# Routing-score key preparation divided by expert across the routing periods, with ScalarE evictions and the GPSIMD second power moved later within each attention period

A Trainium2 kernel in raw Bass, reviewed for correctness before it was run.

## The reference

~~~python
import numpy as np
import jax
import jax.numpy as jnp
def _softmax(x, axis=-1):
    return jax.nn.softmax(x, axis=axis)
def _gelu(x):
    return jax.nn.gelu(x, approximate=True)
def _silu(x):
    return jax.nn.silu(x)
def _sigmoid(x):
    return jax.nn.sigmoid(x)
def _layernorm(x, axis=-1, eps=1e-05):
    m = jnp.mean(x, axis=axis, keepdims=True)
    v = jnp.var(x, axis=axis, keepdims=True)
    return (x - m) / jnp.sqrt(v + eps)
def _scatter_add(tgt, idx, src, axis=0):
    return tgt.at[idx].add(src)
def _segment_sum(src, seg, n):
    return jax.ops.segment_sum(src, seg, n)
kernel_name = 'mk_prb_d1_jaxref_r4_88d2cc'
def setup_inputs(seed: int=0):
    np.random.seed(seed)
    _w = jnp.asarray
    def _L0_attn_setup():
        import jax, jax.numpy as jnp
        import numpy as np
        NUM_HEADS = 16
        EPS = float(jnp.finfo(jnp.float32).eps)
        def rms_norm(x, w):
            ms = jnp.mean(x * x, axis=-1, keepdims=True)
            return x * jax.lax.rsqrt(ms + EPS) * w
        key = jax.random.key(seed)
        k = jax.random.split(key, 5)
        B, N, D = (4, 512, 256)
        Dh = D // NUM_HEADS
        return {'x': jax.random.normal(k[0], (B, N, D), dtype=jnp.float32), 'Wq': jax.random.normal(k[1], (D, D), dtype=jnp.float32) * 0.02, 'Wk': jax.random.normal(k[2], (D, D), dtype=jnp.float32) * 0.02, 'Wv': jax.random.normal(k[3], (D, D), dtype=jnp.float32) * 0.02, 'Wo': jax.random.normal(k[4], (D, D), dtype=jnp.float32) * 0.02, 'qn_w': jnp.ones((Dh,), dtype=jnp.float32), 'kn_w': jnp.ones((Dh,), dtype=jnp.float32)}
    _L0_attn_in = _L0_attn_setup()
    def _L0_ffn_setup():
        import jax, jax.numpy as jnp
        import numpy as np
        LN_EPS = 1e-05
        def layer_norm(x, g, b):
            mu = jnp.mean(x, axis=-1, keepdims=True)
            var = jnp.var(x, axis=-1, keepdims=True)
            return (x - mu) / jnp.sqrt(var + LN_EPS) * g + b
        def balanced_assignment(scores):
            T, E = scores.shape
            C = T // E
            taken = jnp.zeros((T,), dtype=bool)
            parts = []
            for e in range(E):
                s = jnp.where(taken, -jnp.inf, scores[:, e])
                _, idx = jax.lax.top_k(s, C)
                parts.append(idx)
                taken = taken.at[idx].set(True)
            return jnp.concatenate(parts)
        key = jax.random.key(seed)
        ks = jax.random.split(key, 4)
        B, S, D, F, E = (4, 512, 256, 1024, 8)
        return {'x': jax.random.normal(ks[0], (B, S, D), dtype=jnp.float32), 'centroids': jax.random.normal(ks[1], (E, D), dtype=jnp.float32) * 0.1, 'ln_g': jnp.ones((D,), dtype=jnp.float32), 'ln_b': jnp.zeros((D,), dtype=jnp.float32), 'w1': jax.random.normal(ks[2], (E, D, F), dtype=jnp.float32) * 0.02, 'b1': jnp.zeros((E, F), dtype=jnp.float32), 'w2': jax.random.normal(ks[3], (E, F, D), dtype=jnp.float32) * 0.02, 'b2': jnp.zeros((E, D), dtype=jnp.float32)}
    _L0_ffn_in = _L0_ffn_setup()
    _d = {'L0_attn_x': _L0_attn_in['x'], 'L0_attn_Wq': _L0_attn_in['Wq'], 'L0_attn_Wk': _L0_attn_in['Wk'], 'L0_attn_Wv': _L0_attn_in['Wv'], 'L0_attn_Wo': _L0_attn_in['Wo'], 'L0_attn_qn_w': _L0_attn_in['qn_w'], 'L0_attn_kn_w': _L0_attn_in['kn_w'], 'L0_ffn_centroids': _L0_ffn_in['centroids'], 'L0_ffn_ln_g': _L0_ffn_in['ln_g'], 'L0_ffn_ln_b': _L0_ffn_in['ln_b'], 'L0_ffn_w1': _L0_ffn_in['w1'], 'L0_ffn_b1': _L0_ffn_in['b1'], 'L0_ffn_w2': _L0_ffn_in['w2'], 'L0_ffn_b2': _L0_ffn_in['b2']}
    _x0 = _d['L0_attn_x']
    _d['L0_attn_x'] = jax.random.normal(jax.random.fold_in(jax.random.key(seed), 1), (16, 512, 256), dtype=_x0.dtype)
    del _x0
    return _d
def reference(L0_attn_x, L0_attn_Wq, L0_attn_Wk, L0_attn_Wv, L0_attn_Wo, L0_attn_qn_w, L0_attn_kn_w, L0_ffn_centroids, L0_ffn_ln_g, L0_ffn_ln_b, L0_ffn_w1, L0_ffn_b1, L0_ffn_w2, L0_ffn_b2):
    def _L0_attn_ref(x, Wq, Wk, Wv, Wo, qn_w, kn_w):
        import jax, jax.numpy as jnp
        import numpy as np
        NUM_HEADS = 16
        EPS = float(jnp.finfo(jnp.float32).eps)
        def rms_norm(x, w):
            ms = jnp.mean(x * x, axis=-1, keepdims=True)
            return x * jax.lax.rsqrt(ms + EPS) * w
        B, N, D = x.shape
        H = NUM_HEADS
        Dh = D // H
        scale = Dh ** (-0.5)
        def proj(W):
            return (x @ W.T).reshape(B, N, H, Dh).transpose(0, 2, 1, 3)
        q = rms_norm(proj(Wq), qn_w)
        k = rms_norm(proj(Wk), kn_w)
        v = proj(Wv)
        scores = jnp.einsum('bhnd,bhmd->bhnm', q, k) * scale
        attn = jax.nn.softmax(scores, axis=-1)
        out = jnp.einsum('bhnm,bhmd->bhnd', attn, v)
        out = out.transpose(0, 2, 1, 3).reshape(B, N, D)
        return out @ Wo.T
    def _L0_ffn_ref(x, centroids, ln_g, ln_b, w1, b1, w2, b2):
        import jax, jax.numpy as jnp
        import numpy as np
        LN_EPS = 1e-05
        def layer_norm(x, g, b):
            mu = jnp.mean(x, axis=-1, keepdims=True)
            var = jnp.var(x, axis=-1, keepdims=True)
            return (x - mu) / jnp.sqrt(var + LN_EPS) * g + b
        def balanced_assignment(scores):
            T, E = scores.shape
            C = T // E
            taken = jnp.zeros((T,), dtype=bool)
            parts = []
            for e in range(E):
                s = jnp.where(taken, -jnp.inf, scores[:, e])
                _, idx = jax.lax.top_k(s, C)
                parts.append(idx)
                taken = taken.at[idx].set(True)
            return jnp.concatenate(parts)
        D = x.shape[-1]
        feat = x.reshape(-1, D)
        T = feat.shape[0]
        E = centroids.shape[0]
        C = T // E
        norm = layer_norm(feat, ln_g, ln_b)
        scores = jax.lax.stop_gradient(norm @ centroids.T)
        sort_by_expert = balanced_assignment(scores)
        routed = feat[sort_by_expert].reshape(E, C, D)
        h = layer_norm(routed, ln_g, ln_b)
        h = jax.nn.gelu(jnp.einsum('ecd,edf->ecf', h, w1) + b1[:, None, :])
        h = jnp.einsum('ecf,efd->ecd', h, w2) + b2[:, None, :]
        out = routed + h
        inv = jnp.zeros((T,), dtype=jnp.int32).at[sort_by_expert].set(jnp.arange(T, dtype=jnp.int32))
        return out.reshape(T, D)[inv].reshape(x.shape)
    x = L0_attn_x
    xn = _layernorm(x, axis=-1)
    x = x + _L0_attn_ref(xn, L0_attn_Wq, L0_attn_Wk, L0_attn_Wv, L0_attn_Wo, L0_attn_qn_w, L0_attn_kn_w) + _L0_ffn_ref(xn, L0_ffn_centroids, L0_ffn_ln_g, L0_ffn_ln_b, L0_ffn_w1, L0_ffn_b1, L0_ffn_w2, L0_ffn_b2)
    return x
_drawn_inputs = setup_inputs
def setup_inputs(seed=0):
    import zlib
    import numpy as np
    out = dict(_drawn_inputs(seed))
    spreads = {'L0_attn_qn_w': (1.0, 0.6),
     'L0_attn_kn_w': (1.0, 0.6),
     'L0_ffn_ln_g': (1.0, 0.2),
     'L0_ffn_ln_b': (0.0, 0.8),
     'L0_ffn_b1': (0.0, 0.43),
     'L0_ffn_b2': (0.0, 0.1)}
    factors = {'L0_attn_Wq': 8.0, 'L0_attn_Wk': 8.0, 'L0_attn_Wv': 8.0, 'L0_attn_Wo': 8.0}
    for name, (base, spread) in spreads.items():
        noise = np.random.default_rng([zlib.crc32(name.encode()), seed]).standard_normal(out[name].shape)
        drawn = base * np.exp(spread * noise) if base else spread * noise
        out[name] = jnp.asarray(drawn.astype(out[name].dtype))
    for name, factor in factors.items():
        out[name] = (out[name] * factor).astype(out[name].dtype)
    return out
~~~

## The kernel before

This version passed the check below.

Parts that the change does not touch are left out, as marked.

~~~python
import numpy as np
import concourse.bass as bass
from concourse import mybir
from contextlib import ExitStack
F32 = mybir.dt.float32
F32R = mybir.dt.float32r
BF16 = mybir.dt.bfloat16
I32 = mybir.dt.int32
U32 = mybir.dt.uint32
ALU = mybir.AluOpType
ACT = mybir.ActivationFunctionType
AX = mybir.AxisListType
B, N, D = 16, 512, 256
H, DH = 16, 16
E, F = 8, 1024
T = B * N
C = T // E
P = 128
NT = T // P
CH = N // P
KD = D // P
NFC = F // P
LN_EPS = 1e-5
RMS_EPS = float(np.finfo(np.float32).eps)
LOWEST = float(np.finfo(np.float32).min)
SCALE = DH ** -0.5
SAFE_BOUND = 60.0
BITS = 3
CAND = 2 ** BITS - 1
LOW_BITS = 14
HIGH_STEPS = (32 - LOW_BITS) // BITS
LOW_STEPS = -(-LOW_BITS // BITS)
STEPS = HIGH_STEPS + LOW_STEPS
UNIT = 2.0 ** (LOW_BITS + 1)
START = -2.0 ** (31 - LOW_BITS) * UNIT
TAKEN = -2.0 ** 21 * UNIT
STEP = [UNIT * 2.0 ** (BITS * i) for i in reversed(range(HIGH_STEPS))] + [2.0 ** (BITS * i) for i in reversed(range(LOW_STEPS))]
PRODUCTS = ((0, 0), (0, 1), (1, 0))
HS = 32
PERIODS = 8
RING = 6
XRING = 10
XB = 3
VW = DH + 1
SCORE_FROM = 2
ROUTE = 32
ROUNDS = STEPS + 1
COLS = NT // PERIODS
HOT = 4
ORDER = ROUTE + (E - 1) * ROUNDS + 2
def build(nc, a, out):
    with ExitStack() as ctx:
        k = {}
        for name, shape, dt in (("ident", [P, P], F32), ("gain", [P, KD], F32), ("offset", [P, KD], F32),
                                ("order_rows", [P, NT], I32), ("eps_ln", [P, CH], F32), ("half", [P, 2 * CH], F32)):
            k[name] = ctx.enter_context(nc.sbuf_tensor(name, shape, dt))
        t, attention = attention_and_routing(nc, a, out, k, ctx)
# ... lines 58 to 73 left out
        with nc.Block() as block:
# ... lines 75 to 78 left out
            block.gpsimd(gpsimd_program)
def scored(at):
    if at == 2 * (B - SCORE_FROM):
        return B - 1
# ... lines 83 to 96 left out
def attention_and_routing(nc, a, out, k, ctx):
    x_batch = a["x"].rearrange("b (c p) d -> b p c d", p=P)
    out_batch = out.rearrange("(b c p) d -> b p c d", c=CH, p=P)
    parts_dram = nc.dram_tensor("parts", (2, 2, 2, P, N), F32, kind="Internal").ap()
    shift_dram = nc.dram_tensor("shifts", (2, 32, P), F32, kind="Internal").ap()
    def sb(name, shape, dt=F32):
        return ctx.enter_context(nc.sbuf_tensor(name, shape, dt))
    def sb2(name, shape, dt, later):
        with nc.sbuf_tensor(name, shape, dt) as first:
            pass
        return first, sb(f"{name}_{later[0]}", shape, later[1])
    def ps(name, shape):
        return ctx.enter_context(nc.psum_tensor(name, shape, F32))
    def sem(name):
        return ctx.enter_context(nc.semaphore(name))
# ... lines 112 to 118 left out
    flag_f = sb("flag_f", [1, 1])
    flag = sb("flag", [1, 1], I32)
    eps_rms = sb("eps_rms", [P, 1])
    cent = sb("cent", [P, KD, E])
    centg = sb("centg", [P, KD, 32])
    oc = sb("oc", [P, E])
    xb = [sb(f"xb{i}", [P, CH, D]) for i in range(XB)]
    st = [sb(f"st{i}", [P, CH, 6]) for i in range(2)]
    mv = [sb(f"mv{i}", [P, CH, 2]) for i in range(2)]
# ... lines 128 to 131 left out
    xT_w1 = [sb2(f"xT{2 + i}", [P, KD, N], F32, ("w1", F32R)) for i in range(4)]
    xT = [sb(f"xT{i}", [P, KD, N]) for i in range(XRING) if not 2 <= i < 6]
    xT[2:2] = [first for first, _ in xT_w1]
    sT = sb("sT", [P, CH, 32])
# ... lines 136 to 162 left out
    shf = sb("shf", [32, P])
    scores = sb("scores", [P, E, NT])
    tokens = sb("tokens", [P, NT])
    ones_h = sb("ones_h", [P, P], BF16)
# ... lines 167 to 180 left out
    tie = sb("tie", [P, NT])
    sel = sb("sel", [P, NT], BF16)
    taken = sb("taken", [P, NT])
    sel_last = sb("sel_last", [P, NT], BF16)
    rank_last = sb("rank_last", [P, NT])
    slot = sb("slot", [P, NT])
    slot_i = sb("slot_i", [P, NT], I32)
    slot_div = sb("slot_div", [P, NT], I32)
    slot_p = sb("slot_p", [P, NT])
    slot_t = sb("slot_t", [P, NT])
    iota = sb("iota", [P, P])
    S = [ps(f"S{i}", [P, 2, N]) for i in range(2)]
    pv = ps("pv", [P, N])
    W = [ps(f"W{i}", [P, N]) for i in range(2)]
    R = ps("R", [P, N])
    c_w = {n: sem(f"c_load_{n}") for n in "qkvo"}
    c_const, c_hi, c_lo, c_wq, c_flag, c_gain, c_offb, c_oc, c_ocs, c_dve, c_pool, c_below, c_pv = (
        sem(f"c_{n}") for n in ("const", "hi", "lo", "wq", "flag", "gain", "offb", "oc", "ocs", "dve", "pool", "below", "pv"))
    c_xh = [sem(f"c_xh{m}") for m in range(2)]
    c_x0, c_ssq, c_lg, c_rs = (sem(f"c_{n}") for n in ("x0", "ssq", "lg", "rs"))
    s_x = [sem(f"s_x{i}") for i in range(XB)]
    s_bn, s_mv, s_ve, s_rstd, s_v2, s_rstd2, s_xn, s_turn, s_xT, s_sc, s_sT, s_sm, s_score, s_xh, s_xl = (
        sem(f"s_{n}") for n in ("bn", "mv", "ve", "rstd", "v2", "rstd2", "xn", "turn", "xT", "sc", "sT", "sm", "score", "xh", "xl"))
    s_proj, s_raw, s_sq, s_ssq, s_lg, s_rs, s_rk, s_rsq, s_rq, s_full, s_hi, s_lo = (
        sem(f"s_{n}") for n in ("proj", "raw", "sq", "ssq", "lg", "rs", "rk", "rsq", "rq", "full", "hi", "lo"))
    s_part = {(n, part): sem(f"s_part_{n}_{part}") for n in "qk" for part in ("hi", "lo")}
    s_stack = [sem(f"s_stack{u}") for u in range(2)]
    s_vp, s_v, s_qk, s_exp, s_pv, s_oT, s_rden, s_otok, s_on, s_onh, s_onl, s_wo, s_ao = (
        sem(f"s_{n}") for n in ("vp", "v", "qk", "exp", "pv", "oT", "rden", "otok", "on", "onh", "onl", "wo", "ao"))
    s_out = [sem(f"s_out{i}") for i in range(2)]
    g_mm, g_red, g_neg, g_turn, g_shf, g_shh, g_shl, g_out, g_in = (
        sem(f"g_{n}") for n in ("mm", "red", "neg", "turn", "shf", "shh", "shl", "out", "in"))
    r_split, r_key, r_ge, r_pc, r_cnt, r_dg, r_best, r_ch, r_tie, r_sel, r_rank, r_place, r_last, r_eq, r_hot, r_tok, r_order, r_kept = (
        sem(f"r_{n}") for n in ("split", "key", "ge", "pc", "cnt", "dg", "best", "ch", "tie", "sel", "rank", "place", "last",
                                "eq", "hot", "tok", "order", "kept"))
    land = {n: xT[6 + i][:, 0, :].rearrange("p (d f) -> p d f", d=KD) for i, n in enumerate("qkvo")}
    offb = onf[:, 0:KD * P].rearrange("p (d f) -> p d f", d=KD)
    hot_p, hot_t = ([xT[8 + i // 2][:, i % 2, :].bitcast(BF16) if j == 0 else xT[6 + i // 2][:, i % 2, :].bitcast(BF16)
                     for i in range(HOT)] for j in range(2))
    hot_p, hot_t = ([h.rearrange("p (t q) -> p t q", t=COLS) for h in hs] for hs in (hot_p, hot_t))
    hot_e = [xb[0][:, i, :].bitcast(BF16).rearrange("p (t q) -> p t q", t=COLS) for i in range(2)]
    word = xb[0][:, 0:2, :].rearrange("p c d -> p (c d)").bitcast(I32)
    part = xb[1][:, 0:2, :].rearrange("p c d -> p (c d)").bitcast(I32)
    low = xb[2][:, 0:2, :].rearrange("p c d -> p (c d)").rearrange("p (e t) -> p e t", e=E)
    high_key, low_key = R[:, 5 * NT:6 * NT], R[:, 6 * NT:7 * NT]
    CONSTS = 8
    def load_x(e, m):
        if m >= XB:
            e.wait_ge(s_turn, 2 * (m - XB) + 2)
        e.dma_start(xb[m % XB][:, :, :], x_batch[m]).then_inc(s_x[m % XB], 16)
    def load_first_x(e, half):
        at = slice(2 * half, 2 * half + 2)
        e.dma_start(xb[0][:, at, :], x_batch[0][:, at, :]).then_inc((s_x[0], c_x0)[half], 16)
    def put_part(e, nb, u, n, part):
        i = "qk".index(n)
        done = 2 * (2 * nb + u) + (1 if n == "k" else 2)
        e.wait_ge(s_hi if part == "hi" else s_lo, done)
        if nb and part == "hi" and n == "k":
            e.wait_ge(s_stack[u], 192 * nb)
        e.dma_start(parts_dram[u, i, ("hi", "lo").index(part)],
                    (hi if part == "hi" else lo)[:, i, :].bitcast(F32)).then_inc(s_part[n, part], 16)
    def put_parts(e, nb, u):
        for n in "kq":
            put_part(e, nb, u, n, "hi")
            put_part(e, nb, u, n, "lo")
    def stack_rows(e, u, n, part, r):
        src = parts_dram[u, "qk".index(n), part].rearrange("(p e d) n -> e d p n", e=2, d=DH)
        for h in range(2):
            e.dma_start(stack[n][u][64 * h + DH * r:64 * h + DH * (r + 1), :, :].bitcast(F32),
                        src[h]).then_inc(s_stack[u], 16)
    def get_stack(e, nb, u):
        if nb:
            e.wait_ge(s_qk, HS * (nb - 1) + 16 * u + 16)
        half = 16 * (2 * nb + u + 1)
        e.wait_ge(s_part["k", "hi"], half)
        stack_rows(e, u, "k", 0, 0)
        stack_rows(e, u, "k", 0, 2)
        e.wait_ge(s_part["k", "lo"], half)
        stack_rows(e, u, "k", 1, 1)
        e.wait_ge(s_part["q", "hi"], half)
        stack_rows(e, u, "q", 0, 0)
        stack_rows(e, u, "q", 0, 1)
        e.wait_ge(s_part["q", "lo"], half)
        stack_rows(e, u, "q", 1, 2)
# ... lines 265 to 290 left out
    def sync_program(e, x):
        load_first_x(e, 0)
        for dst, src in ((k["ident"][:, :], a["ident"]), (cent[:, :, :], a["centroids"]),
                         (k["gain"][:, :], a["ln_g"]), (k["offset"][:, :], a["ln_b"]), (qk_row[:, :, :], a["qk_row"]),
                         (tokens[:, :], a["tokens"]), (cand[:, :, :], a["cand"]), (iota[:, :], a["iota"])):
            e.dma_start(dst, src).then_inc(c_const, 16)
        load_x(e, 1)
        e.dma_start(land["o"], a["wo"]).then_inc(c_w["o"], 16)
        load_x(e, 2)
        first_stack(e)
        e.wait_ge(c_flag, 2)
# ... lines 302 to 317 left out
    def turn_x(e, m, d):
# ... lines 319 to 324 left out
        for c in range(CH):
            ins = e.transpose(to[:, c * P:(c + 1) * P], xb[m % XB][:, c, d * P:(d + 1) * P], k["ident"][:, :])
        ins.then_inc(s_turn, 1)
    def score_x(e, m):
# ... lines 329 to 442 left out
    def tensor_program(e, x):
# ... lines 444 to 472 left out
        for b in range(B):
            nb = b + 1
            for kk in range(PERIODS):
# ... lines 476 to 485 left out
                if at:
                    weigh(e, 2 * at - 2)
                    weigh(e, 2 * at - 1)
                if scored(at - 3) is not None:
                    score_x(e, scored(at - 3))
                if at in range(ORDER + 1, ORDER + 5):
                    order_tensor(e, 2 * (at - ORDER) - 2)
# ... lines 493 to 505 left out
                if b and kk in (4, 5):
                    project_o(e, b - 1, kk - 4)
                if scored(at - 1) is not None:
                    turn_x(e, scored(at - 1), 0)
                if scored(at - 2) is not None:
                    turn_x(e, scored(at - 2), 1)
                ex, i = routed(at)
                if ex is not None and (ex < E - 1 or i == 0):
                    route_tensor(e, ex, i)
        weigh(e, 16 * B - 2)
# ... lines 516 to 524 left out
        project_o(e, B - 1, 1)
    def evict_xT(e, m, d):
        e.wait_ge(s_turn, 2 * m + d + 1)
        if m >= XRING:
# ... lines 529 to 551 left out
    def inverse_rms(e, nb, u):
# ... lines 553 to 560 left out
        e.activation(rs[u][:, :], lg[:, :], ACT.Exp, scale=-0.5).then_inc(s_rs, 1)
    def evict_o(e, b, i):
        e.wait_ge(s_wo, 2 * b + i + 1)
        if b:
            e.wait_ge(s_out[i], 16 * b)
        e.activation(ao[i][:, :, :].rearrange("p c d -> p (c d)"), W[i][:, :], ACT.Copy).then_inc(s_ao, 1)
    def put_out(e, b, i):
        e.wait_ge(s_ao, 2 * b + i + 1)
        e.dma_start(out_batch[b][:, 2 * i:2 * i + 2, :], ao[i][:, :, :]).then_inc(s_out[i], 16)
    def softmax(e, n):
        e.wait_ge(s_qk, n + 1)
        if n >= RING:
            e.wait_ge(s_pv, (n - RING) // 2 + 1)
        e.activation(prob[n % RING][:, :, :], S[n % 2][:, :, :], ACT.Exp).then_inc(s_exp, 1)
    def scalar_program(e, x):
        load_first_x(e, 1)
        for n in "kqv":
            e.dma_start(land[n], a[f"w{n}"]).then_inc(c_w[n], 16)
        e.preload_act_table_set("natural_log_exp_and_others")
        for n in "kqv":
            e.wait_ge(c_w[n], 16)
            e.activation(w[n][0][:, :, :], land[n], ACT.Copy).then_inc(c_hi, 1)
        round_first(e, 0)
        keep_first(e, 0)
        e.wait_ge(c_w["o"], 16)
        e.activation(w["o"][0][:, :, :], land["o"], ACT.Copy).then_inc(c_hi, 1)
        load_x(e, 3)
        first_square(e, 1)
        first_inverse_rms(e, 1)
        first_square(e, 0)
        first_inverse_rms(e, 0)
        first_round(e, 1)
        round_first(e, 1)
        first_round(e, 0)
        put_part(e, 0, 0, "q", "hi")
        put_part(e, 0, 0, "q", "lo")
        keep_first(e, 1)
        load_x(e, 4)
        inverse_rms(e, 0, 1)
        for b in range(B):
            nb = b + 1
            for kk in range(PERIODS):
                at = PERIODS * b + kk
                if scored(at - 2) is not None:
                    evict_xT(e, scored(at - 2), 0)
                if scored(at - 3) is not None:
                    evict_xT(e, scored(at - 3), 1)
                    if scored(at - 3) + XB < B:
                        load_x(e, scored(at - 3) + XB)
                if b and kk in (5, 6):
                    evict_o(e, b - 1, kk - 5)
                softmax(e, 4 * at)
                for u in range(2):
                    if nb < B and squares_at(nb, u) + 1 == at:
                        inverse_rms(e, nb, u)
                softmax(e, 4 * at + 1)
                if b and kk in (5, 6):
                    put_out(e, b - 1, kk - 5)
                softmax(e, 4 * at + 2)
                softmax(e, 4 * at + 3)
        x["first_gelus"](e)
        for i in range(2):
            evict_o(e, B - 1, i)
            put_out(e, B - 1, i)
    def moments(e, m):
        e.wait_ge(s_x[m % XB], 16 * (m // XB + 1))
        if m >= 2:
            e.wait_ge(s_mv, m - 1)
        for c in range(CH):
            if m == 0 and c == 2:
                e.wait_ge(c_x0, 16)
            ins = e.bn_stats(st[m % 2][:, c, :], xb[m % XB][:, c, :])
        ins.then_inc(s_bn, 1)
        e.wait_ge(s_bn, m + 1)
        for c in range(CH):
            ins = e.bn_aggr(mv[m % 2][:, c, :], st[m % 2][:, c, :])
        ins.then_inc(s_mv, 1)
        e.wait_ge(s_mv, m + 1)
        if m >= 2:
            e.wait_ge(s_rstd, m - 1)
        e.tensor_scalar(veps[m % 2][:, :], mv[m % 2][:, :, 1], LN_EPS, None, ALU.add).then_inc(s_ve, 1)
    def norm_x(e, m):
        e.wait_ge(s_rstd, m + 1)
        for c in range(CH):
            ins = e.tensor_scalar(xb[m % XB][:, c, :], xb[m % XB][:, c, :], mv[m % 2][:, c, 0:1], rstd[m % 2][:, c:c + 1],
                                  ALU.subtract, ALU.mult)
        ins.then_inc(s_xn, 1)
    def second_variance(e, m):
        i, n = m % 2, 3 * m
        if m >= 2:
            e.wait_ge(s_rstd2, m - 1)
        e.tensor_tensor(var2[i][:, :], rstd[i][:, :], rstd[i][:, :], ALU.mult).then_inc(s_v2, 1)
        e.wait_ge(s_v2, n + 1)
        e.tensor_tensor(var2[i][:, :], var2[i][:, :], mv[i][:, :, 1], ALU.mult).then_inc(s_v2, 1)
        e.wait_ge(s_v2, n + 2)
        e.tensor_scalar(var2[i][:, :], var2[i][:, :], LN_EPS, None, ALU.add).then_inc(s_v2, 1)
    def split_first(e, m):
        for d in range(KD):
            e.wait_ge(c_xh[m], d + 1)
# ... lines 660 to 670 left out
    def keep_score(e, m):
# ... lines 672 to 677 left out
        if m:
            e.wait_ge(s_score, m)
        e.tensor_tensor(sm[:, :, :], sT[:, :, 0:E], rstd2[m % 2][:, :].unsqueeze(2).broadcast_to([P, CH, E]),
                        ALU.mult).then_inc(s_sm, 1)
        e.wait_ge(s_sm, m + 1)
        e.tensor_tensor(scores[:, :, CH * m:CH * (m + 1)].rearrange("p e c -> p c e"), sm[:, :, :],
                        oc[:, :].unsqueeze(1).broadcast_to([P, CH, E]), ALU.add).then_inc(s_score, 1)
    def turn_raw(e, nb, i):
        u, n = i // 2, i % 2
# ... lines 687 to 698 left out
        if n == "k":
            e.wait_ge(s_rk, done + 1)
        else:
            e.wait_ge(s_rq, done + 1)
        if done:
            e.wait_ge(s_lo, 2 * (done - 1) + (1 if n == "k" else 2))
        i = "qk".index(n)
        e.transpose(full[:, i, :], raw[u][:, i, :]).then_inc(s_full, 1)
    def copy_v(e, nb, i):
        e.wait_ge(s_vp, 2 * nb + i + 1)
        if nb >= 2:
            e.wait_ge(s_pv, 16 * (nb - 1))
        e.tensor_copy(v[nb % 2][:, 2 * i:2 * i + 2, :, 0:DH],
                      W[i][:, :].rearrange("p (c h d) -> p c h d", c=2, h=H)).then_inc(s_v, 1)
    def denominators(e, b, q):
        n = 4 * b + q
        e.wait_ge(s_pv, 4 * n + 4)
        if n >= 2:
            e.wait_ge(s_otok, n - 1)
        e.transpose(oT[n % 2][:, :, :].rearrange("p r w -> p (r w)"), pv[:, :]).then_inc(s_oT, 1)
        e.wait_ge(s_oT, n + 1)
        e.reciprocal(rden[n % 2][:, :], oT[n % 2][:, :, DH]).then_inc(s_rden, 1)
    def turn_o(e, b, u):
        n = 2 * b + u
        e.wait_ge(s_otok, 2 * n + 2)
        if n:
            e.wait_ge(s_onl, n)
        e.transpose(onf[:, :], otok[:, :, :].rearrange("p r w -> p (r w)")).then_inc(s_on, 1)
    def shift_vector(e, n):
        for i in range(16):
            p, c = i // 4, i % 4
            e.wait_ge(g_mm, 16 * n + i + 1)
            e.tensor_reduce(mx[:, p, :, c], S[i % 2][:, :, :], AX.X, ALU.max).then_inc(g_red, 1)
        e.wait_ge(g_red, 16 * n + 16)
        e.tensor_scalar(mx[:, :, :, :], mx[:, :, :, :], -1.0, None, ALU.mult).then_inc(g_neg, 1)
        e.wait_ge(g_turn, n + 1)
        e.tensor_copy(shf[:, :], S[0][0:32, 0, 0:P]).then_inc(g_shf, 1)
        e.wait_ge(g_shf, n + 1)
        e.tensor_copy(sh[0][:, :], shf[:, :]).then_inc(g_shh, 1)
        e.wait_ge(g_shh, n + 1)
        e.tensor_tensor(sh[1][:, :], shf[:, :], sh[0][:, :].bitcast(F32), ALU.subtract).then_inc(g_shl, 1)
    def split_scores(e):
        words = scores[:, :, :].rearrange("p e t -> p (e t)")
        e.wait_ge(s_score, B)
        e.tensor_scalar(word, words.bitcast(I32), 31, 1, ALU.arith_shift_right, ALU.logical_shift_right).then_inc(r_split, 1)
        e.wait_ge(r_split, 1)
        e.tensor_tensor(word, word, words.bitcast(I32), ALU.bitwise_xor).then_inc(r_split, 1)
        e.wait_ge(r_split, 2)
        e.tensor_scalar(part, word, LOW_BITS, None, ALU.arith_shift_right).then_inc(r_split, 1)
        e.wait_ge(r_split, 3)
        e.tensor_scalar(words, part, UNIT, None, ALU.mult).then_inc(r_split, 1)
        e.tensor_scalar(word, word, 2 ** LOW_BITS - 1, None, ALU.bitwise_and).then_inc(r_split, 1)
        e.wait_ge(r_split, 5)
        e.tensor_copy(low[:, :, :].rearrange("p e t -> p (e t)"), word).then_inc(r_split, 1)
    def ask(e, ex, i):
        n = STEPS * ex + i
        if i == 0:
            if ex == 0:
                e.wait_ge(r_split, 6)
            else:
                e.wait_ge(r_sel, 2 * ex)
            e.scalar_tensor_tensor(high_key, taken[:, :], TAKEN, scores[:, ex, :], ALU.mult, ALU.add).then_inc(r_key, 1)
            e.memset(best[:, :], START).then_inc(r_key, 1)
            e.wait_ge(r_key, 4 * ex + 2)
        elif i == HIGH_STEPS:
            e.wait_ge(r_best, n)
            e.scalar_tensor_tensor(low_key, high_key, best[:, 0:1], low[:, ex, :], ALU.subtract, ALU.add).then_inc(r_key, 1)
            e.wait_ge(r_key, 4 * ex + 3)
            e.memset(best[:, :], 0.0).then_inc(r_key, 1)
            e.wait_ge(r_key, 4 * ex + 4)
        else:
            e.wait_ge(r_best, n)
        key = high_key if i < HIGH_STEPS else low_key
        e.scalar_tensor_tensor(ge[:, :, :], key.unsqueeze(1).broadcast_to([P, CAND, NT]), best[:, 0:1],
                               cand[:, i, :].unsqueeze(2).broadcast_to([P, CAND, NT]), ALU.subtract, ALU.is_ge).then_inc(r_ge, 1)
        e.wait_ge(r_ge, n + 1)
        e.tensor_reduce(part_cnt[:, :], ge[:, :, :], AX.X, ALU.add).then_inc(r_pc, 1)
    def answer(e, ex, i):
        n = STEPS * ex + i
        e.wait_ge(r_cnt, n + 1)
        e.tensor_scalar(gem[:, :], R[:, 0:CAND], float(C), None, ALU.is_ge, ALU.add, accum_out=digit[:, :]).then_inc(r_dg, 1)
        e.wait_ge(r_dg, n + 1)
        e.scalar_tensor_tensor(best[:, :], digit[:, :], STEP[i], best[:, :], ALU.mult, ALU.add).then_inc(r_best, 1)
    def choose(e, ex):
        n = 3 * ex
        e.wait_ge(r_best, STEPS * (ex + 1))
        e.tensor_scalar(gt[:, :], low_key, best[:, 0:1], None, ALU.is_gt).then_inc(r_ch, 1)
        e.tensor_scalar(eq[:, :], low_key, best[:, 0:1], None, ALU.is_equal).then_inc(r_ch, 1)
        e.wait_ge(r_ch, n + 1)
        e.tensor_reduce(gt_cnt[:, :], gt[:, :], AX.X, ALU.add).then_inc(r_ch, 1)
    def choose_ties(e, ex):
        e.wait_ge(r_tie, ex + 1)
        e.tensor_scalar(need[:, :], R[:, 0:1], -1.0, float(C), ALU.mult, ALU.add).then_inc(r_place, 1)
        e.tensor_tensor_scan(csum[:, 1:1 + NT], R[:, 2 * NT:3 * NT], zero[:, :], 0.0, ALU.add, ALU.add).then_inc(r_place, 1)
        e.wait_ge(r_place, 8 * ex + 2)
        e.tensor_tensor(rank[:, :], R[:, NT:2 * NT], csum[:, 0:NT], ALU.add).then_inc(r_place, 1)
        e.wait_ge(r_place, 8 * ex + 3)
        e.scalar_tensor_tensor(tie[:, :], rank[:, :], need[:, 0:1], eq[:, :], ALU.is_lt, ALU.mult).then_inc(r_place, 1)
        e.wait_ge(r_place, 8 * ex + 4)
        e.tensor_tensor(sel[:, :], gt[:, :], tie[:, :], ALU.add).then_inc(r_sel, 1)
        e.wait_ge(r_sel, 2 * ex + 1)
        e.tensor_tensor(taken[:, :], taken[:, :], sel[:, :], ALU.add).then_inc(r_sel, 1)
    def place(e, ex):
# ... lines 802 to 816 left out
    def place_rest(e):
# ... lines 818 to 826 left out
        e.wait_ge(r_last, 5)
        e.tensor_scalar(slot_div[:, :], slot_i[:, :], P.bit_length() - 1, None, ALU.logical_shift_right).then_inc(r_last, 1)
        e.tensor_scalar(slot_i[:, :], slot_i[:, :], P - 1, None, ALU.bitwise_and).then_inc(r_last, 1)
        e.wait_ge(r_last, 6)
        e.tensor_copy(slot_t[:, :], slot_div[:, :]).then_inc(r_last, 1)
# ... lines 832 to 853 left out
    def vector_program(e, x):
# ... lines 855 to 874 left out
        e.tensor_scalar(flag[:, :], flag_f[:, :], SAFE_BOUND / DH, None, ALU.is_gt).then_inc(c_flag, 1)
        split_first(e, 0)
        moments(e, 1)
        turn_raw(e, 0, 1)
        split_weights(e, "v")
        first_sums(e, 1)
        second_variance(e, 0)
        turn_raw(e, 0, 0)
        norm_x(e, 1)
        first_sums(e, 0)
        turn_back(e, 0, 0, "k")
        turn_raw(e, 0, 3)
        first_rest(e, 1)
        turn_raw(e, 0, 2)
        turn_back(e, 0, 0, "q")
        first_rest(e, 0)
        copy_v(e, 0, 0)
        split_first(e, 1)
        copy_v(e, 0, 1)
        e.wait_ge(c_oc, 1)
        e.tensor_copy(oc[:, :], pv[:, 0:E]).then_inc(c_ocs, 1)
        second_variance(e, 1)
        e.wait_ge(c_ocs, 1)
        keep_score(e, 0)
        sum_squares(e, 0, 1)
        turn_raw(e, 1, 0)
        split_weights(e, "o")
        keep_score(e, 1)
        e.wait_ge(c_flag, 2)
        needed = e.value_load(flag[0:1, 0:1], min_val=0, max_val=1)
        turn_back(e, 0, 1, "k")
        turn_back(e, 0, 1, "q")
        for b in range(B):
            nb = b + 1
            for kk in range(PERIODS):
                at = PERIODS * b + kk
                if kk % 4 == 0:
                    with e.If(needed > 0):
                        shift_vector(e, 2 * b + kk // 4)
                ex, i = routed(at)
                if at == ROUTE:
                    split_scores(e)
                if ex is not None and i == 0 and ex:
                    choose_ties(e, ex - 1)
                if ex is not None and i == 1 and ex:
                    place(e, ex - 1)
                if ex is not None and ex < E - 1:
                    if i:
                        answer(e, ex, i - 1)
                    if i < STEPS:
                        ask(e, ex, i)
                    else:
                        choose(e, ex)
                if ex == E - 1 and i == 0:
                    rest(e)
                if ex == E - 1 and i == 1:
                    place_rest(e)
                if at in range(ORDER, ORDER + 4):
                    order_columns(e, 2 * (at - ORDER))
                for m in (nb, nb + 1):
                    for i in range(4):
                        if m < B and qk_at(m, i) + 1 == at:
                            turn_raw(e, m, i)
                if scored(at) is not None:
                    moments(e, scored(at))
                if scored(at - 1) is not None:
                    norm_x(e, scored(at - 1))
                    second_variance(e, scored(at - 1))
                if scored(at - 3) is not None:
                    keep_score(e, scored(at - 3))
                for u in range(2):
                    if nb < B and squares_at(nb, u) == at:
                        sum_squares(e, nb, u)
                for i in range(2):
                    if nb < B and v_at(nb, i) + 1 == at:
                        copy_v(e, nb, i)
                if b and kk == 1:
                    turn_o(e, b - 1, 1)
                if kk == 5:
                    turn_o(e, b, 0)
                if b and kk == 0:
                    denominators(e, b - 1, 3)
                if kk in (2, 4, 6):
                    denominators(e, b, kk // 2 - 1)
                for u in range(2):
                    if nb < B and back_at(nb, u) == at:
                        turn_back(e, nb, u, "k")
                        turn_back(e, nb, u, "q")
                if at in range(ORDER, ORDER + 4):
                    order_columns(e, 2 * (at - ORDER) + 1)
                if at == ORDER + 4:
                    keep_order(e)
                if nb == B and kk in (3, 4):
                    x["first_w1"](e, 2 * kk - 6)
                    x["first_w1"](e, 2 * kk - 5)
                if nb == B and kk == 5:
                    x["first_moments"](e, 0)
                if nb == B and kk == 6:
                    x["first_scale"](e, 0)
                    x["first_moments"](e, 1)
                if nb == B and kk == 7:
                    for d in range(KD):
                        x["first_affine"](e, d)
                    for d in range(KD):
                        x["split_n"](e, 0, d)
                    x["first_scale"](e, 1)
        denominators(e, B - 1, 3)
        turn_o(e, B - 1, 1)
    def first_power(e, m):
        e.wait_ge(s_ve, m + 1)
        if m >= 2:
            e.wait_ge(s_v2, 3 * (m - 1))
        e.tensor_tensor(rstd[m % 2][:, :], veps[m % 2][:, :], k["half"][:, 0:CH], ALU.pow).then_inc(s_rstd, 1)
    def second_power(e, m):
        e.wait_ge(s_v2, 3 * m + 3)
        if m >= 2:
            e.wait_ge(s_sm, m - 1)
        e.tensor_tensor(rstd2[m % 2][:, :], var2[m % 2][:, :], k["half"][:, 0:CH], ALU.pow).then_inc(s_rstd2, 1)
    def split_x(e, nb):
        src, i = xT[nb % XRING], nb % 2
        e.wait_ge(s_xT, 2 * nb + 2)
        if nb >= 2:
            e.wait_ge(s_vp, 2 * (nb - 1))
        e.tensor_copy(xh[i][:, :, :], src[:, :, :]).then_inc(s_xh, 1)
        e.wait_ge(s_xh, nb - 1)
        for d in range(KD):
            e.tensor_tensor(xl[i][:, d, :], src[:, d, :], xh[i][:, d, :].bitcast(F32), ALU.subtract).then_inc(s_xl, 1)
    def square(e, nb, i):
        u, n = i // 2, i % 2
        e.wait_ge(s_raw, 4 * nb + turn_of(nb, i) + 1)
# ... lines 1005 to 1046 left out
        e.wait_ge(s_on, n + 1)
        if b:
            e.wait_ge(s_wo, 2 * b)
        e.tensor_copy(onh[:, u, :], onf[:, :]).then_inc(s_onh, 1)
        e.wait_ge(s_onh, n + 1)
        e.tensor_tensor(onl[:, u, :], onf[:, :], onh[:, u, :].bitcast(F32), ALU.subtract).then_inc(s_onl, 1)
    def order_tokens(e, i):
        e.wait_ge(r_eq, i + 1)
        if i >= HOT:
            e.wait_ge(r_order, i - HOT + 1)
        e.tensor_tensor(hot_t[i % HOT][:, :, NT:2 * NT], hot_e[i % 2],
                        iota[:, COLS * i:COLS * (i + 1)].unsqueeze(2).broadcast_to([P, COLS, NT]), ALU.mult).then_inc(r_tok, 1)
    def gpsimd_program(e, x):
        e.memset(k["eps_ln"][:, :], LN_EPS)
        e.memset(k["half"][:, :], -0.5).then_inc(c_below, 1)
        for i in range(2):
            e.memset(v[i][:, :, :, :], 1.0)
            ins = e.memset(stack["k"][i][:, :, :].bitcast(F32), 1.0)
        ins.then_inc(c_pool, 1)
        e.wait_ge(c_below, 1)
        first_power(e, 0)
        e.wait_ge(s_xn, 1)
        e.memset(below[:, :], 1.0).then_inc(c_below, 1)
        e.wait_ge(c_below, 2)
        e.affine_select(out=below[:, :], in_=below[:, :], compare_op=ALU.is_ge, fill=0.0,
                        base=-1, pattern=[[1, P]], channel_multiplier=-1).then_inc(c_below, 1)
        first_power(e, 1)
        first_scale_qk(e)
        second_power(e, 0)
        square(e, 0, 3)
        square(e, 0, 2)
        second_power(e, 1)
        scale_qk(e, 0, 1)
        square(e, 1, 0)
        split_qk(e, 0, 1)
        for b in range(B):
            nb = b + 1
            for kk in range(PERIODS):
                at = PERIODS * b + kk
                if scored(at) is not None:
                    first_power(e, scored(at))
                if scored(at - 1) is not None:
                    second_power(e, scored(at - 1))
                for m in (nb, nb + 1):
                    for i in range(4):
                        if m < B and qk_at(m, i) + 1 == at:
                            square(e, m, i)
                if b and kk == 0:
                    divide(e, b - 1, 3)
                    split_o(e, b - 1, 0)
                for u in range(2):
                    if nb < B and squares_at(nb, u) + 1 == at:
                        scale_qk(e, nb, u)
                if nb < B and (back_at(nb, 0) + 1 == at):
                    split_qk(e, nb, 0)
                if kk in (2, 4, 6):
                    divide(e, b, kk // 2 - 1)
                if b and kk == 3:
                    split_o(e, b - 1, 1)
                if b + 2 < B and kk == 5:
                    split_x(e, b + 2)
                if at in range(ORDER, ORDER + 4):
                    order_tokens(e, 2 * (at - ORDER))
                    order_tokens(e, 2 * (at - ORDER) + 1)
                if nb == B and kk in (2, 4):
                    for c in range(CH):
                        x["gather"](e, kk // 2 - 1, c)
                if nb == B and kk == 5:
                    x["scales"](e, 0)
                if nb < B and back_at(nb, 1) == at:
                    split_qk(e, nb, 1)
        split_o(e, B - 1, 0)
        x["scales"](e, 1)
        divide(e, B - 1, 3)
        split_o(e, B - 1, 1)
    def flat(tile):
        return tile[:, :, :].rearrange("p a b -> p (a b)")
    tiles = dict(xT=xT, xb=xb, xh=xh, xl=xl, stack=stack, prob=prob, sq=sq, full=full, hi=hi, lo=lo,
                 act=[later for n in "qk" for _, later in w_act[n]], w1=[later for _, later in xT_w1],
                 nT=[later for _, later in raw_nT], v_hid=v1_hid, prob_hid=[later for _, later in prob_hid],
                 oT_hid=[later for _, later in oT_hid],
                 scores=scores, onh=onh, onl=onl, flat=flat, S=S, pv=pv, W=W, R=R,
                 s_xl=s_xl, s_sc=s_sc, s_vp=s_vp, s_ssq=s_ssq, s_lo=s_lo, s_part=s_part, s_exp=s_exp, s_oT=s_oT, s_wo=s_wo,
                 s_pv=s_pv, s_ao=s_ao, s_out=s_out, s_raw=s_raw, s_full=s_full, s_rsq=s_rsq, r_key=r_key, r_order=r_order,
                 r_kept=r_kept)
    return tiles, dict(sync=sync_program, tensor=tensor_program, scalar=scalar_program, vector=vector_program,
                       gpsimd=gpsimd_program)
def experts(nc, a, out, k, ctx, t):
    U = 2
    UNITS = E * U
    UP = 4
    SPLITS = 4
    G = 4
    def sb(name, shape, dt=F32):
        return ctx.enter_context(nc.sbuf_tensor(name, shape, dt))
    def sem(name):
        return ctx.enter_context(nc.semaphore(name))
    flat = t["flat"]
    w1raw = [t["xT"][d] for d in range(KD)]
    w2raw = [flat(t["xT"][6 + i]) for i in range(2)]
    w1 = [t["w1"][KD * i:KD * (i + 1)] for i in range(2)]
    w2 = [[flat(t[n][i]) for i in range(2)] for n in ("xh", "xl")]
    b1 = sb("b1", [P, E, NFC])
    b2 = [flat(t["scores"])[:, D * i:D * (i + 1)] for i in range(2)]
    order = k["order_rows"]
    g = [flat(t["xb"][1]), flat(t["xb"][2]), flat(t["xT"][8]), flat(t["xT"][9])]
    g = [x.rearrange("p (c d) -> p c d", c=CH) for x in g]
    z = flat(t["sq"]).rearrange("p (c d) -> p c d", c=CH)
# ... lines 1155 to 1401 left out
    def split_n(e, n, d):
# ... lines 1403 to 1406 left out
        elif n:
            for part in t["s_part"].values():
                e.wait_ge(part, 32 * B)
        e.tensor_copy(nT[u][0][:, d, :], nf[:, d, :]).then_inc(f_nh, 1)
        e.wait_ge(f_nh, 2 * n + d + 1)
# ... lines 1412 to 1525 left out
def kernel(**inputs):
# ... lines 1527 to 1551 left out
    for name, v in arrays.items():
        v = np.ascontiguousarray(v)
        maps[f"in_{name}"] = v
        aps[name] = nc.dram_tensor(f"in_{name}", v.shape, mybir.dt.from_np(v.dtype), kind="ExternalInput").ap()
    out = nc.dram_tensor("out", (T, D), F32, kind="ExternalOutput").ap()
# ... lines 1557 to 1560 left out
~~~

## The change

The conversion of scores into sortable high and low words was one burst over all eight experts at period `ROUTE`. It now runs one expert at a time, with the next expert prepared while the current one is searched, so VectorE is not held up by one long block. ScalarE issues its first two softmaxes of a period before the `xT` and output evictions, and GPSIMD runs `second_power` after its attention work, so the attention pipeline gets its inputs sooner.

~~~diff
--- before.py
+++ after.py
@@ -218,10 +218,10 @@
     hot_p, hot_t = ([xT[8 + i // 2][:, i % 2, :].bitcast(BF16) if j == 0 else xT[6 + i // 2][:, i % 2, :].bitcast(BF16)
                      for i in range(HOT)] for j in range(2))
     hot_p, hot_t = ([h.rearrange("p (t q) -> p t q", t=COLS) for h in hs] for hs in (hot_p, hot_t))
     hot_e = [xb[0][:, i, :].bitcast(BF16).rearrange("p (t q) -> p t q", t=COLS) for i in range(2)]
-    word = xb[0][:, 0:2, :].rearrange("p c d -> p (c d)").bitcast(I32)
-    part = xb[1][:, 0:2, :].rearrange("p c d -> p (c d)").bitcast(I32)
+    word = xb[0][:, 0:2, :].rearrange("p c d -> p (c d)").bitcast(I32).rearrange("p (e t) -> p e t", e=E)
+    part = xb[1][:, 0:2, :].rearrange("p c d -> p (c d)").bitcast(I32).rearrange("p (e t) -> p e t", e=E)
     low = xb[2][:, 0:2, :].rearrange("p c d -> p (c d)").rearrange("p (e t) -> p e t", e=E)
     high_key, low_key = R[:, 5 * NT:6 * NT], R[:, 6 * NT:7 * NT]
     CONSTS = 8
     def load_x(e, m):
@@ -600,22 +600,21 @@
         for b in range(B):
             nb = b + 1
             for kk in range(PERIODS):
                 at = PERIODS * b + kk
-                if scored(at - 2) is not None:
-                    evict_xT(e, scored(at - 2), 0)
-                if scored(at - 3) is not None:
-                    evict_xT(e, scored(at - 3), 1)
-                    if scored(at - 3) + XB < B:
-                        load_x(e, scored(at - 3) + XB)
-                if b and kk in (5, 6):
-                    evict_o(e, b - 1, kk - 5)
                 softmax(e, 4 * at)
                 for u in range(2):
                     if nb < B and squares_at(nb, u) + 1 == at:
                         inverse_rms(e, nb, u)
                 softmax(e, 4 * at + 1)
+                if scored(at - 3) is not None:
+                    evict_xT(e, scored(at - 3), 1)
+                    if scored(at - 3) + XB < B:
+                        load_x(e, scored(at - 3) + XB)
+                if scored(at - 2) is not None:
+                    evict_xT(e, scored(at - 2), 0)
                 if b and kk in (5, 6):
+                    evict_o(e, b - 1, kk - 5)
                     put_out(e, b - 1, kk - 5)
                 softmax(e, 4 * at + 2)
                 softmax(e, 4 * at + 3)
         x["first_gelus"](e)
@@ -736,28 +735,30 @@
         e.wait_ge(g_shf, n + 1)
         e.tensor_copy(sh[0][:, :], shf[:, :]).then_inc(g_shh, 1)
         e.wait_ge(g_shh, n + 1)
         e.tensor_tensor(sh[1][:, :], shf[:, :], sh[0][:, :].bitcast(F32), ALU.subtract).then_inc(g_shl, 1)
-    def split_scores(e):
-        words = scores[:, :, :].rearrange("p e t -> p (e t)")
-        e.wait_ge(s_score, B)
-        e.tensor_scalar(word, words.bitcast(I32), 31, 1, ALU.arith_shift_right, ALU.logical_shift_right).then_inc(r_split, 1)
-        e.wait_ge(r_split, 1)
-        e.tensor_tensor(word, word, words.bitcast(I32), ALU.bitwise_xor).then_inc(r_split, 1)
-        e.wait_ge(r_split, 2)
-        e.tensor_scalar(part, word, LOW_BITS, None, ALU.arith_shift_right).then_inc(r_split, 1)
-        e.wait_ge(r_split, 3)
-        e.tensor_scalar(words, part, UNIT, None, ALU.mult).then_inc(r_split, 1)
-        e.tensor_scalar(word, word, 2 ** LOW_BITS - 1, None, ALU.bitwise_and).then_inc(r_split, 1)
-        e.wait_ge(r_split, 5)
-        e.tensor_copy(low[:, :, :].rearrange("p e t -> p (e t)"), word).then_inc(r_split, 1)
+    def split_scores(e, ex):
+        bits, words, parts = (t[:, ex, :] for t in (word, scores.bitcast(I32), part))
+        if ex == 0:
+            e.wait_ge(s_score, B)
+        e.tensor_scalar(bits, words, 31, 1, ALU.arith_shift_right, ALU.logical_shift_right).then_inc(r_split, 1)
+        e.wait_ge(r_split, 6 * ex + 1)
+        e.tensor_tensor(bits, bits, words, ALU.bitwise_xor).then_inc(r_split, 1)
+        e.wait_ge(r_split, 6 * ex + 2)
+        e.tensor_scalar(parts, bits, LOW_BITS, None, ALU.arith_shift_right).then_inc(r_split, 1)
+        e.wait_ge(r_split, 6 * ex + 3)
+        e.tensor_scalar(scores[:, ex, :], parts, UNIT, None, ALU.mult).then_inc(r_split, 1)
+        e.tensor_scalar(bits, bits, 2 ** LOW_BITS - 1, None, ALU.bitwise_and).then_inc(r_split, 1)
+        e.wait_ge(r_split, 6 * ex + 5)
+        e.tensor_copy(low[:, ex, :], bits).then_inc(r_split, 1)
     def ask(e, ex, i):
         n = STEPS * ex + i
         if i == 0:
             if ex == 0:
                 e.wait_ge(r_split, 6)
             else:
                 e.wait_ge(r_sel, 2 * ex)
+                e.wait_ge(r_split, 6 * ex + 6)
             e.scalar_tensor_tensor(high_key, taken[:, :], TAKEN, scores[:, ex, :], ALU.mult, ALU.add).then_inc(r_key, 1)
             e.memset(best[:, :], START).then_inc(r_key, 1)
             e.wait_ge(r_key, 4 * ex + 2)
         elif i == HIGH_STEPS:
@@ -912,9 +913,9 @@
                     with e.If(needed > 0):
                         shift_vector(e, 2 * b + kk // 4)
                 ex, i = routed(at)
                 if at == ROUTE:
-                    split_scores(e)
+                    split_scores(e, 0)
                 if ex is not None and i == 0 and ex:
                     choose_ties(e, ex - 1)
                 if ex is not None and i == 1 and ex:
                     place(e, ex - 1)
@@ -959,8 +960,10 @@
                 for u in range(2):
                     if nb < B and back_at(nb, u) == at:
                         turn_back(e, nb, u, "k")
                         turn_back(e, nb, u, "q")
+                if ex is not None and ex < E - 2 and i == 6:
+                    split_scores(e, ex + 1)
                 if at in range(ORDER, ORDER + 4):
                     order_columns(e, 2 * (at - ORDER) + 1)
                 if at == ORDER + 4:
                     keep_order(e)
@@ -1084,10 +1087,8 @@
             for kk in range(PERIODS):
                 at = PERIODS * b + kk
                 if scored(at) is not None:
                     first_power(e, scored(at))
-                if scored(at - 1) is not None:
-                    second_power(e, scored(at - 1))
                 for m in (nb, nb + 1):
                     for i in range(4):
                         if m < B and qk_at(m, i) + 1 == at:
                             square(e, m, i)
@@ -1104,8 +1105,10 @@
                 if b and kk == 3:
                     split_o(e, b - 1, 1)
                 if b + 2 < B and kk == 5:
                     split_x(e, b + 2)
+                if scored(at - 1) is not None:
+                    second_power(e, scored(at - 1))
                 if at in range(ORDER, ORDER + 4):
                     order_tokens(e, 2 * (at - ORDER))
                     order_tokens(e, 2 * (at - ORDER) + 1)
                 if nb == B and kk in (2, 4):
~~~

## The check

The check is the build for the chip, then a run in the instruction-level simulator with its race detector on. The run must end, and the outputs must be finite and agree with the reference within bounds. The ways it can end:

A. it passes
B. a data race: two accesses to the same memory (SBUF, PSUM or DRAM) that nothing orders, a PSUM bank conflict among them
C. a semaphore race: a wait that different increments can meet, or an increment or clear that is not ordered with a wait and can change what the wait sees
D. deadlock or hang: instructions wait on each other for ever, whether the build finds the cycle, the simulator stops, or the run times out
E. NaN or inf turns up in an output or on the way
F. wrong values: finite, but they differ from the reference by more than the check allows
G. a read of memory that was never written or still holds another tile's data, or an access out of bounds
H. the build refuses the kernel: no space, an operand or instruction that the hardware rules do not allow, or a check of the builder such as low-precision accumulation
I. the chip stops the program with an error

## The review, before the run

**Constants.** `HIGH_STEPS` is 6, `LOW_STEPS` 5, `STEPS` 11, `ROUNDS` 12 and `ORDER` 118. Taking the hidden `routed` to count `ROUNDS` periods per expert from `ROUTE`, expert `ex` starts at period 32 + 12·ex. Only experts 0 to 6 are asked; the last takes the rest. Splits are therefore needed for experts 0 to 6. The guard `ex < E - 2` with `split_scores(e, ex + 1)` names experts 1 to 6, which is the right set.

**Inside `split_scores`.** Each call adds six to `r_split`, and its waits at `6 * ex + 1`, `+ 2`, `+ 3` and `+ 5` match. Skill page "VectorE: DVE Perf Modes" says a read after a write on that engine needs a semaphore; each such step here has one. Before call `ex + 1`, `ask` for `ex` has waited for `6 * ex + 6`, so counts from two calls cannot mix.

**Longer life of `word` and `part`.** They overlay `xb[0]` and `xb[1]`.
- The intended last use is period 98.
- `hot_e` takes `xb[0]` at 118, on the same engine.
- The gather into `xb[1]` comes at 122.
- The wait on `s_score` at `B` orders all earlier x traffic.
- `low` is read until period 110, as before.

**Is each split issued? This deserves the least trust.** The new call is `if ex is not None and ex < E - 2 and i == 6:`. The name `i` is bound by `ex, i = routed(at)` near the top of the period body. Between that line and the new test, the same function runs two Python loops that rebind it:
- `for m in (nb, nb + 1):` with `for i in range(4):` leaves `i` at 3.
- `for i in range(2):` around `copy_v` leaves `i` at 1.

Both loops run in every period, because their conditions sit inside the bodies. At the new test `i` is always 1, so `i == 6` is never true. The older uses of the routed `i` (`choose_ties`, `place`, `answer`, `ask`, `choose`, `rest`, `place_rest`) all stand above these loops, so the earlier version was not affected.

Only `split_scores(e, 0)` is emitted, and `r_split` ends at 6. At period 44, `ask(e, 1, 0)` waits on `r_sel` at 2, which `choose_ties(e, 0)` supplies. It then reaches `e.wait_ge(r_split, 6 * ex + 6)`, which is 12. Nothing else visible increments `r_split`, so VectorE stops there. TensorE then lacks the reductions, transposes and copies that VectorE supplies, and the other engines stop in turn. Without that wait, unsplit scores would have given wrong values; with it, the program hangs.

**ScalarE order.** `evict_xT` and `evict_o` now follow `softmax(e, 4 * at + 1)`. `score_x` on TensorE consumes the eviction of the same period, so scores 4·at and 4·at+1 must be issued before it. The hidden lines ahead of `weigh` have room for that, and two `S` buffers suit it. The ring wait of `softmax(e, 4 * at + 1)` is `s_pv` ≥ 2·at−2, met by the previous period. `put_out` still waits on `s_ao`. `load_x` keeps its `s_turn` wait.

**GPSIMD order.** `second_power` still waits on `s_v2`. The visible VectorE wait on `s_rstd2` in `second_variance` asks for `m - 1`, satisfied by an earlier batch's call. No new cycle is visible.

**Layouts and build.** `word` and `part` become [P, 8, 64], matching `scores` and `low`. `scores.bitcast(I32)` acts on the tensor rather than a slice, unlike other bitcasts in the code; this is a small build risk.

**Numerics.** The operations and constants are the same per element.

A 1%, B 1%, C 1%, D 91%, E 0.5%, F 1%, G 0.5%, H 4%, I 0%.

Forecast: D

## The result

The version deadlocked.

~~~text
DeadlockException: Deadlock detected!
simulate(): machine quiescent with 23 timeline(s) still parked — deadlock:
  core 0 I-11831: parked on SemWait { wait: SyncWait { sync_type: semaphore, id: 161, ant_name: Some("s_qk"), wait_mode: sem_ge_imm, wait_value: Some(181), wait_reg: None }, receive_overhead_ns: 4 }
  core 0 I-15471: parked on SemWait { wait: SyncWait { sync_type: semaphore, id: 183, ant_name: Some("r_split"), wait_mode: sem_ge_imm, wait_value: Some(12), wait_reg: None }, receive_overhead_ns: 7 }
  core 0 I-15472: parked on DeviceAcquire { device: Engine { engine: DVE, component: WAIT_STAGE }, role: OTHER, parts: DeviceParts { mask: 65535, mode: 0 } }
  core 0 I-15474: parked on DeviceAcquire { device: Engine { engine: DVE, component: WAIT_STAGE }, role: OTHER, parts: DeviceParts { mask: 65535, mode: 0 } }
  core 0 I-15476: parked on DeviceAcquire { device: Engine { engine: DVE, component: WAIT_STAGE }, role: OTHER, parts: DeviceParts { mask: 65535, mode: 0 } }
  core 0 I-15478: parked on DeviceAcquire { device: Engine { engine: DVE, component: WAIT_STAGE }, role: OTHER, parts: DeviceParts { mask: 65535, mode: 0 } }
  core 0 I-19676: parked on SemWait { wait: SyncWait { sync_type: semaphore, id: 165, ant_name: Some("s_rden"), wait_mode: sem_ge_imm, wait_value: Some(22), wait_reg: None }, receive_overhead_ns: 8 }
  core 0 I-4015: parked on DeviceAcquire { device: Engine { engine: PE, component: WAIT_STAGE }, role: OTHER, parts: DeviceParts { mask: 65535, mode: 0 } }
  core 0 I-4015: parked on SemWait { wait: SyncWait { sync_type: semaphore, id: 186, ant_name: Some("r_pc"), wait_mode: sem_ge_imm, wait_value: Some(12), wait_reg: None }, receive_overhead_ns: 29 }
  core 0 I-4016: parked on DeviceAcquire { device: Engine { engine: PE, component: WAIT_STAGE }, role: OTHER, parts: DeviceParts { mask: 65535, mode: 0 } }
  core 0 I-4018: parked on DeviceAcquire { device: Engine { engine: PE, component: WAIT_STAGE }, role: OTHER, parts: DeviceParts { mask: 65535, mode: 0 } }
  core 0 I-4020: parked on DeviceAcquire { device: Engine { engine: PE, component: WAIT_STAGE }, role: OTHER, parts: DeviceParts { mask: 65535, mode: 0 } }
  core 0 I-4021: parked on DeviceAcquire { device: Engine { engine: PE, component: WAIT_STAGE }, role: OTHER, parts: DeviceParts { mask: 65535, mode: 0 } }
  core 0 I-4023: parked on DeviceAcquire { device: Engine { engine: PE, component: WAIT_STAGE }, role: OTHER, parts: DeviceParts { mask: 65535, mode: 0 } }
[cut]
~~~

## The repair

A later version passed the same check. Against the failing version:

~~~diff
--- before.py
+++ after.py
@@ -955,19 +955,19 @@
                     turn_o(e, b, 0)
                 if b and kk == 0:
                     denominators(e, b - 1, 3)
                 if kk in (2, 4, 6):
                     denominators(e, b, kk // 2 - 1)
                 for u in range(2):
                     if nb < B and back_at(nb, u) == at:
                         turn_back(e, nb, u, "k")
                         turn_back(e, nb, u, "q")
-                if ex is not None and ex < E - 2 and i == 6:
+                if routed(at)[1] == 6 and ex < E - 2:
                     split_scores(e, ex + 1)
                 if at in range(ORDER, ORDER + 4):
                     order_columns(e, 2 * (at - ORDER) + 1)
                 if at == ORDER + 4:
                     keep_order(e)
                 if nb == B and kk in (3, 4):
                     x["first_w1"](e, 2 * kk - 6)
                     x["first_w1"](e, 2 * kk - 5)
                 if nb == B and kk == 5:
~~~

## Why

The fault is the guard added to VectorE's period body:

`if ex is not None and ex < E - 2 and i == 6:`

The `i` it means was bound by `ex, i = routed(at)` near the top of the same body. Two plain Python loops rebind it before the guard. `for i in range(4):`, inside `for m in (nb, nb + 1):`, leaves it at 3. `for i in range(2):` around `copy_v` then leaves it at 1. Both loops run in every period, since their conditions are inside them. So `i` is 1 at the guard, and `split_scores(e, ex + 1)` is never emitted.

The counts follow. Only `split_scores(e, 0)` exists, with six increments, so `r_split` can reach 6. `ask(e, 1, 0)` executes `e.wait_ge(r_split, 6 * ex + 6)`, which is 12. The tool shows that wait: I-15471 parked on `r_split` with `wait_value: Some(12)`.

In code order, the increments should come from `split_scores(e, 1)`, six periods after `ROUTE`, ahead of the waiter on VectorE itself. They are absent rather than late. There is no cycle at the root. One wait cannot be met, and the other engines queue up behind it:

- `r_pc` at 12: each `ask` adds one to `r_pc`, and expert 0 makes 11 of them (`STEPS`). The twelfth is the `tensor_reduce` in `ask(e, 1, 0)`, which stands after the blocked wait. I-4015, listed with the PE wait stage, needs it.
- `s_rden` at 22: `denominators` adds one per call, so the 22nd is n = 21, that is b = 5, q = 1, issued at kk = 4 of batch 5. That is period 44, and in VectorE's code it follows `ask`. `divide` on GPSIMD is the likely waiter; its wait is in lines left out.
- `s_qk` at 181: `softmax(e, 180)` is the first softmax of period 45. Its scores come from TensorE, which is held at `r_pc`.

These three fit expert 1 starting at period 44, which is 32 + 12.

The repair is one line:

`if routed(at)[1] == 6 and ex < E - 2:`

It asks `routed` again instead of using the overwritten name. The splits for experts 1 to 6 are then emitted, each adds six increments, and `6 * ex + 6` is reached before each `ask`. This cures the fault: the missing work is done, and the wait is kept. Dropping the wait would only have let `ask` read scores that were never split (not run).

The repair leaves the rest of the change alone: the three-dimensional `word` and `part`, `scores.bitcast(I32)`, the later evictions on ScalarE and the later `second_power`. With all of them in place the check passes, so none contributed to the failure.

The tool does not print the value of `r_split`; 6 is counted from the code. The list is cut, so some of the 23 parked timelines are not seen. The body of `routed` is left out. The repaired line drops `ex is not None`, so it relies on the second value of `routed` never being 6 when `ex` is None; the pass supports that.

## On a chip

It would hang on a chip as well (not run): VectorE would wait for `r_split` to reach 12, and the program holds no instruction that takes it there. This rests on the code; the Trainium skill's page "Debugging Trainium Hangs" lists semaphore waits that cannot be satisfied among the kernel-level causes of a hang.

## The review in hindsight

The review was right in letter and in cause. The deciding step was to ask whether each split is issued at all, and to follow the name `i` from `ex, i = routed(at)` through the two loops to the guard, where it is "always 1". It then compared an `r_split` that ends at 6 with the 12 that `ask(e, 1, 0)` needs, and the tool printed that wait.

Its inference that experts take `ROUNDS` periods each from `ROUTE`, made with `routed` hidden, placed the stop at period 44. The parked waits on `s_rden` 22 and `s_qk` 181 agree.

Its small doubt about `scores.bitcast(I32)` was not borne out: the repaired version keeps that expression and passes. The doubt was given little weight and did not change the forecast of D.

## What to carry to other kernels

When a new block is added late in a long unrolled loop body, look up where each name in its condition was last bound. In Python an inner `for i in range(...)` that makes at least one trip overwrites an outer `i`, even when its guarded body does nothing. When one burst of work is divided into conditional calls with waits on cumulative counts, list the trips on which each call is emitted and compare the total of increments with the largest wait. A missing call can stop every engine, so look in the list of parked waits for the one whose increment is nowhere in the emitted program.
